# A change to a kernel

A Trainium2 kernel in raw Bass. Each change is traced through the code before it is run; then its result is given, and at the end why.

## The inputs

From the reference program:

~~~python
kernel_name = 'mk_vit_tower_postln_d1_tok_img1024_r4_8a078d'
~~~

The reference program's inputs, by name, type and shape:

~~~text
x: float32 [16, 3, 96, 96]
L0_tok_W: float32 [768, 256]
L0_attn_ln1_g: float32 [256]
L0_attn_ln1_b: float32 [256]
L0_attn_Wqkv: float32 [256, 768]
L0_attn_bqkv: float32 [768]
L0_attn_Wo: float32 [256, 256]
L0_attn_bo: float32 [256]
L0_attn_ln2_g: float32 [256]
L0_attn_ln2_b: float32 [256]
L0_attn_W1: float32 [256, 1024]
L0_attn_b1: float32 [1024]
L0_attn_W2: float32 [1024, 256]
L0_attn_b2: float32 [256]
L0_ffn_W1: float32 [8, 256, 1024]
L0_ffn_b1: float32 [8, 1024]
L0_ffn_W2: float32 [8, 1024, 256]
L0_ffn_b2: float32 [8, 256]
L0_ffn_Wr: float32 [256, 8]
L0_ffn_br: float32 [8]
~~~

## The kernel

This version passes the check below. Parts that the changes do not touch are left out, as marked.

~~~python
from contextlib import ExitStack
import numpy as np
import concourse.bass as bass
from concourse.bass import ds
from concourse import mybir
ALU = mybir.AluOpType
ACT = mybir.ActivationFunctionType
F32 = mybir.dt.float32
BF16 = mybir.dt.bfloat16
I32 = mybir.dt.int32
AX = mybir.AxisListType.X
P = 128
IMGS, SEQ, D, H, HD = 16, 36, 256, 16, 16
TOK = IMGS * SEQ
KT = D // P
TILES = [(t, min(P, TOK - t)) for t in range(0, TOK, P)]
NT = len(TILES)
PATCH_K = 3 * 16 * 16 // P
F = 1024
FT = F // P
E = 8
PAIRS = IMGS // 2
EARLY_IMGS = 2 * P // SEQ // 2 * 2
HG = 3
GROUPS = [(o, min(HG, H - o)) for o in range(0, H, HG)]
VW = HD + 1
HB = 3 * HG
OT_AT = 2 * HB * VW
HO = 2 * HB
CH = P
NCH = (TOK - E) // CH + E
EXP_W = KT * F + FT * D
ROW_W = D + 2
EPS = 1e-5
NEG = -1e30
def const_layout():
    at, out = 0, {}
    for name, w in (("ident", P), ("headmask", 4), ("cos", NT * HD), ("sin", NT * HD), ("before", P), ("ones", P),
                    ("vmask", H * VW), ("causal", 8 * SEQ), ("id64", 64), ("tokno", NT), ("thr", E * NT),
                    ("earlier", E * E), ("chunkno", (NCH + 1) * E), ("slotno", CH), ("eidx", E)):
        out[name] = (at, at + w)
        at += w
    return out, at
def shape_constants():
# ... lines 45 to 47 left out
    def put(name, a):
        lo, hi = lay[name]
        c[:, lo:hi] = np.broadcast_to(a, (P,) + a.shape[1:]).reshape(P, hi - lo)
# ... lines 51 to 64 left out
    put("causal", np.tile(ca, (1, 8)))
    put("id64", (q[:, None] == np.arange(64)[None, :]).astype(np.float32))
    put("tokno", p[:, None] + P * np.arange(NT)[None, :] + 1.0)
    put("thr", np.tile(CH * np.arange(NT), E)[None, :])
# ... lines 69 to 73 left out
def tower(nc, xT_d, tokw_d, wqkv_d, wo_d, w1_d, w2_d, we_d, wr_d, b1_d, rows_d, cols_d, eb_d, const_d, out_d):
    ctx = ExitStack()
    with ctx:
        def sb(name, shape, dt=F32):
            return ctx.enter_context(nc.sbuf_tensor(name, shape, dt))
        def sem(name):
            return ctx.enter_context(nc.semaphore(name))
        lay, cw = const_layout()
        const = sb("const", [P, cw])
        def cst(name):
            return const[:, lay[name][0]:lay[name][1]]
        ident = cst("ident")
        xs_dram = nc.dram_tensor("chunk_rows", [(NCH + 1) * CH, ROW_W], F32, kind="Internal").ap()
        eb_dram = nc.dram_tensor("expert_bias_parts", [3, E * D], BF16, kind="Internal").ap()
        v_dram = nc.dram_tensor("v_scratch", [TOK, D], F32, kind="Internal").ap()
        RES = 2
# ... lines 90 to 92 left out
        def carve(n):
            at[0] += n
            assert at[0] <= (E - RES) * EXP_W
            return early[:, at[0] - n:at[0]]
# ... lines 97 to 115 left out
        res = sb("res", [P, NT, D])
        mid = sb("mid", [P, NT, D])
        pay = sb("pay", [P, NT, ROW_W])
        x2 = carve(NT * D).rearrange("p (i c) -> p i c", i=NT)
# ... lines 120 to 122 left out
        mv = sb("mv", [P, NT, 2])
        nw = sb("nw", [P, 4, NT])
# ... lines 125 to 130 left out
        QTW = TOK + 32
        qT = scr[:, 3584:3584 + KT * QTW].rearrange("p (t n) -> p t n", t=KT)
        pT = scr[:, 4800:4800 + 1536].rearrange("p (b g n) -> p b g n", b=2, g=len(GROUPS))
        on = scr[:, 6336:6336 + 2 * HO * HD].rearrange("p (b n) -> p b n", b=2)
# ... lines 135 to 148 left out
        EBP = E * D // P
# ... lines 150 to 170 left out
        score = [ctx.enter_context(nc.psum_tensor(f"bank{b}{b + 1}", [P, 1024], F32)) for b in (0, 2)]
        bank = [score[b // 2][:, (b % 2) * 512:(b % 2 + 1) * 512] for b in range(4)]
        bank45 = ctx.enter_context(nc.psum_tensor("bank45", [P, 1024], F32))
        bank += [bank45[:, 0:512], bank45[:, 512:1024]]
        bank67 = ctx.enter_context(nc.psum_tensor("bank67", [P, 1024], F32))
# ... lines 176 to 187 left out
        pl = sem("pl")
# ... lines 189 to 211 left out
        oT_mm = sem("oT_mm")
        oT_ready = sem("oT_ready")
        mid_ready = sem("mid_ready")
        wo_mm = sem("wo_mm")
        x2_ready = sem("x2_ready")
        hx_ready = sem("hx_ready")
        up_mm = sem("up_mm")
# ... lines 219 to 225 left out
        eb_rest = sem("eb_rest")
        ebp_out = sem("ebp_out")
        ebr_in = sem("ebr_in")
        zero_ready = sem("zero_ready")
        rows_cleared = sem("rows_cleared")
        bf_ready = sem("bf_ready")
        logit_mm = sem("logit_mm")
        shift_ready = sem("shift_ready")
        expl_ready = sem("expl_ready")
        onehot_ready = sem("onehot_ready")
        rank_mm = sem("rank_mm")
        stat_ready = sem("stat_ready")
        row_ready = sem("row_ready")
        pay_ready = sem("pay_ready")
        meta_ready = sem("meta_ready")
        xs_out = sem("xs_out")
        x0_in = sem("x0_in")
        xe_in = sem("xe_in")
        xeT_mm = sem("xeT_mm")
        xeT_ready = sem("xeT_ready")
        perm_ready = sem("perm_ready")
        b1s_ready = sem("b1s_ready")
        w1s_ready, eup_mm, gh_ready, eh_ready = ([sem(f"{name}{s}") for s in range(2)] for name in
                                                 ("w1s_ready", "eup_mm", "gh_ready", "eh_ready"))
        ey_mm = sem("ey_mm")
        xk_ready = sem("xk_ready")
        y_room = sem("y_room")
        eout_ready = sem("eout_ready")
        store_begun = sem("store_begun")
        eout_room = sem("eout_room")
        estep = [sem(f"estep{j}") for j in range(14)]
        block = ctx.enter_context(nc.Block())
        def inverse_root(eng, link, vh, y, a, b, var):
            link(eng.tensor_scalar(vh, var, EPS, -0.5, ALU.add, ALU.mult))
            link(eng.tensor_scalar(y.bitcast(I32), vh.bitcast(I32), -0.5, float(0x5F3759DF - 0x40400000),
                                   ALU.mult, ALU.add))
            for _ in range(3):
                if y.shape[1] == 1:
                    link(eng.scalar_tensor_tensor(out=b, in0=y, scalar=y, in1=vh, op0=ALU.mult, op1=ALU.mult))
                else:
                    link(eng.tensor_tensor(a, y, y, ALU.mult))
                    link(eng.tensor_tensor(b, a, vh, ALU.mult))
                link(eng.scalar_tensor_tensor(out=y, in0=b, scalar=1.5, in1=y, op0=ALU.add, op1=ALU.mult))
        def chunks_in_use(eng):
            eng.wait_ge(meta_ready, 2)
            return eng.value_load(metai[0:1, NCH + 1:NCH + 2], min_val=1, max_val=NCH)
        @block.sync
        def _(sp):
            for k in range(PATCH_K):
                sp.dma_start(xT[:, k, :], xT_d[:, k, :]).then_inc(xt_in[k], 16)
                sp.dma_start(tokw[:, k, :], tokw_d[:, k, :]).then_inc(xt_in[k], 16)
            sp.dma_start(const[:, :], const_d).then_inc(const_in, 16)
            sp.dma_start(cols[:, :], cols_d).then_inc(const_in, 16)
            sp.dma_start(rows[:, :], rows_d.broadcast_to((P, 5 * D + E))).then_inc(rows_in, 16)
            sp.dma_start(wqkv[:, :, :], wqkv_d).then_inc(wqkv_in, 16)
# ... lines 281 to 290 left out
            for i, (t0, n) in enumerate(TILES):
                sp.wait_ge(vt_ready, i + 1)
                sp.dma_start(v_dram[t0:t0 + n, :], vt[0:n, i, :]).then_inc(vt_out[i], 16)
                if i in (2, NT - 1):
                    part = 0 if i == 2 else 1
                    lo, hi = (0, EARLY_IMGS) if part == 0 else (EARLY_IMGS, IMGS)
                    for t in range(2) if part == 0 else range(2, NT):
                        sp.wait_ge(vt_out[t], 16)
                    for j in range(HG):
                        sp.dma_start(vrep[SEQ * j:SEQ * (j + 1), lo:hi, :],
                                     v_dram.rearrange("(i k) c -> k i c", k=SEQ)[:, lo:hi, :])\
                            .then_inc(vrep_in[part], 16)
            for e in range(RES):
                sp.dma_start(we[:, e * EXP_W:(e + 1) * EXP_W], we_d[e]).then_inc(we_in[e], 16)
            sp.wait_ge(eb_split, 3)
            sp.dma_start(eb_dram.rearrange("s (p c) -> p s c", p=P), ebp[:, :, :]).then_inc(ebp_out, 16)
            sp.wait_ge(av_mm, PAIRS)
            sp.wait_ge(ebp_out, 16)
            for e in range(RES, E - 1):
                sp.dma_start(we[:, e * EXP_W:(e + 1) * EXP_W], we_d[e]).then_inc(we_in[e], 16)
            sp.wait_ge(oT_ready, PAIRS)
            sp.dma_start(ebr, eb_dram).then_inc(ebr_in, 16)
            sp.wait_ge(up_mm, 2 * FT)
# ... lines 314 to 326 left out
        def _(pe):
            def transpose_tile(l, i):
                t0, n = TILES[i]
                b = bank[(1 if l == 2 else 5) + i % 2]
                pe.wait_ge(nrm_ready[l], i + 1)
                if i >= 2:
                    pe.wait_ge(nT_ready[l], i - 1)
                for k in range(KT):
                    last = pe.transpose(b[:, k * P:k * P + n], nrm[l][0:n, i, k * P:(k + 1) * P], ident[0:n, 0:n])
                last.then_inc(nT_mm[l], 1)
            def embed(i, k):
                t0, n = TILES[i]
                last = pe.matmul(bank[i][0:n, 0:D], xT[:, k, t0:t0 + n], tokw[:, k, :],
                                 start=(k == 0), stop=(k == PATCH_K - 1))
                if k == PATCH_K - 1:
                    last.then_inc(tok_mm, 1)
# ... lines 343 to 368 left out
            def project_v(i):
                t0, n = TILES[i]
                dst = bank[6 if i == NT - 1 else 2 * (i % 2) + 1]
                for k in range(KT):
                    last = pe.matmul(dst[0:n, 0:D], nT[:, k, t0:t0 + n], wqkv[:, k, 2 * D:3 * D],
                                     start=(k == 0), stop=(k == KT - 1))
                last.then_inc(v_mm, 1)
            def turn_qk(i):
                t0, n = TILES[i]
                pe.wait_ge(rope_ready, i + 1)
                if i == 0:
                    pe.wait_ge(res_ready, NT)
                else:
                    pe.wait_ge(qT_ready, i)
                    pe.wait_ge(km_ready, i)
                for j, dst in enumerate((bank[4][:, 0:P], bank[4][:, P:2 * P], bank[7][:, 0:P], bank[4][:, 2 * P:3 * P])):
                    last = pe.transpose(dst[:, 0:n], ropec[0:n, i % 2, j * P:(j + 1) * P], ident[0:n, 0:n])
                last.then_inc(qkT_mm, 1)
            transpose_tile(0, 1)
            for i in range(NT):
                project_qk(i)
                if i < NT - 1:
                    project_v(i)
                if i + 2 < NT:
                    transpose_tile(0, i + 2)
                if i >= 1:
                    turn_qk(i - 1)
            def scores(p):
                tiles = -(-min((2 * p + 1) * SEQ + 64, TOK) // P)
                pe.wait_ge(qT_ready, tiles)
                pe.wait_ge(km_ready, tiles)
                if p == 0:
                    pe.wait_ge(mask_ready, 2)
                    pe.wait_ge(qk_ready, NT)
                    pe.wait_ge(vt_ready, NT - 1)
                if p == PAIRS - 1:
                    pe.wait_ge(qpad_ready, 1)
                if p >= 2:
                    pe.wait_ge(dif_ready, p - 1)
                for half in range(2):
                    r = slice(64 * half, 64 * half + 64)
                    for im in range(2):
                        pe.matmul(bank[2 * (p % 2) + half][64 * im:64 * im + 64, 0:8 * SEQ], id64[r, :], caus[r, :],
                                  start=True, stop=False, skip_group_check=True)
                for t in range(KT):
                    for half in range(2):
                        r = slice(64 * half, 64 * half + 64)
                        for im in range(2):
                            q0 = (2 * p + im) * SEQ
                            last = pe.matmul(bank[2 * (p % 2) + half][64 * im:64 * im + 64,
                                                                      t * 4 * SEQ:(t + 1) * 4 * SEQ],
                                             qT[r, t, q0:q0 + 64], km[r, t, :, q0:q0 + SEQ],
                                             start=False, stop=True, skip_group_check=True)
                last.then_inc(score_mm, 1)
            def turn_probs(p):
                pe.wait_ge(prob_ready, p + 1)
                if p >= 1:
                    pe.wait_ge(pT_ready, p)
                else:
                    pe.wait_ge(nT_ready[0], NT)
                    pe.wait_ge(qT_ready, NT)
                    pe.wait_ge(km_ready, NT)
                for g, (o, nh) in enumerate(GROUPS):
                    last = pe.transpose(bank45[0:nh * SEQ, g * P:(g + 1) * P],
                                        prob[:, p % 2, o * SEQ:(o + nh) * SEQ], ident)
                last.then_inc(pT_mm, 1)
            def values(p):
                pe.wait_ge(pT_ready, p + 1)
                pe.wait_ge(vb_ready, p + 2)
                if p == 0:
                    pe.wait_ge(vt_ready, NT)
                if 1 <= p < PAIRS - 1:
                    pe.wait_ge(on_ready, p)
                    pe.wait_ge(oT_ready, p)
                for g, (o, nh) in enumerate(GROUPS):
                    dst = bank[(4 if p == PAIRS - 1 else 6) + g // 3][:, 0:2 * HB * VW].rearrange("p (i n) -> p i n", i=2)
                    last = pe.matmul(dst[:, :, (g % 3) * HG * VW:(g % 3 + 1) * HG * VW], pT[0:nh * SEQ, p % 2, g, :],
                                     vb[0:nh * SEQ, 2 * p:2 * p + 2, o:o + HG, :].rearrange("p i o c -> p i (o c)"),
                                     start=True, stop=True)
                last.then_inc(av_mm, 1)
            def turn_out(p):
                pe.wait_ge(on_ready, p + 1)
                if p == PAIRS - 1:
                    pe.wait_ge(oT_ready, p)
                for k in range(KT):
                    last = pe.transpose(bank[6 + k][:, OT_AT:OT_AT + P], on[:, p % 2, k * P:(k + 1) * P], ident)
                last.then_inc(oT_mm, 1)
            def out_proj(i):
                t0, n = TILES[i]
                if i == 0:
                    pe.wait_ge(mlp_in, 64)
                    pe.wait_ge(dif_ready, PAIRS)
                if i == 3:
                    pe.wait_ge(pT_ready, PAIRS)
                pe.wait_ge(oT_ready, -(-(t0 + n) // (2 * SEQ)))
                for k in range(KT):
                    last = pe.matmul(bank[i][0:n, 0:D], oT[:, k, t0:t0 + n], wo[:, k, :],
                                     start=(k == 0), stop=(k == KT - 1))
                last.then_inc(wo_mm, 1)
            project_v(NT - 1)
            scores(0)
            scores(1)
            turn_qk(NT - 1)
            scores(2)
            turn_probs(0)
            for p in range(2, PAIRS):
                if p >= 3:
                    scores(p)
                    turn_out(p - 3)
                turn_probs(p - 1)
                values(p - 2)
            out_proj(0)
            out_proj(1)
            turn_out(PAIRS - 3)
            turn_probs(PAIRS - 1)
            values(PAIRS - 2)
            values(PAIRS - 1)
            out_proj(2)
            turn_out(PAIRS - 2)
            turn_out(PAIRS - 1)
            out_proj(3)
            for i in range(3):
                transpose_tile(1, i)
            out_proj(4)
            HT = TOK // 2
            half_tiles = [-(-HT * (s + 1) // P) for s in range(2)]
            for s in range(2):
                pe.wait_ge(nT_ready[1], half_tiles[s])
                for j in range(FT):
                    q = s * FT + j
                    if q == 0:
                        pe.wait_ge(x2_ready, NT)
                    if q == FT - 3:
                        for i in range(half_tiles[0], NT):
                            transpose_tile(1, i)
                    if q >= 4:
                        pe.wait_ge(hid_ready, q - 3)
                    for k in range(KT):
                        last = pe.matmul(bank[q % 4][:, 0:HT], w1[:, k, j * P:(j + 1) * P],
                                         nT[:, k, s * HT:(s + 1) * HT], start=(k == 0), stop=(k == KT - 1))
                    last.then_inc(up_mm, 1)
            for i, (t0, n) in enumerate(TILES):
                pe.wait_ge(hid_ready, FT if t0 + n <= HT else 2 * FT)
                if i == 1:
                    pe.wait_ge(nT_ready[1], NT)
                for j in range(FT):
                    last = pe.matmul(bank[(4 + i) % 8][0:n, 0:D], hidT[:, j, t0:t0 + n], w2[:, j, :],
                                     start=(j == 0), stop=(j == FT - 1))
                last.then_inc(down_mm, 1)
            def logits(i):
                t0, n = TILES[i]
                if i == 0:
                    pe.wait_ge(rows_in, 16)
                pe.matmul(bank[3][0:n, i * E:(i + 1) * E], cst("ones")[0:1, 0:n], rows[0:1, 5 * D:],
                          start=True, stop=False)
                pe.wait_ge(nT_ready[2], i + 1)
                for k in range(KT):
                    last = pe.matmul(bank[3][0:n, i * E:(i + 1) * E], nT[:, k, t0:t0 + n], wr[:, k, :],
                                     start=False, stop=(k == KT - 1))
                return last
            transpose_tile(2, 0)
# ... lines 530 to 536 left out
            for i in range(NT + 1):
                for j in range(min(i + 1, NT)):
                    last = pe.matmul(bank[4][:, i * E:(i + 1) * E], beforeb[:, :] if j == i else onesb[:, :],
                                     onehotb[:, j, :], start=(j == 0), stop=(j == min(i, NT - 1)))
            last.then_inc(rank_mm, 1)
            def turn_rows(c):
                pe.wait_ge(xe_in, 16 * c)
                for k in range(KT):
                    last = pe.transpose(bank[5][:, k * P:(k + 1) * P], xe[:, k * P:(k + 1) * P], ident)
                last.then_inc(xeT_mm, 1)
            def expert_up(c, first=False):
                pe.wait_ge(xeT_ready, c + 1)
                for s in range(2):
                    pe.wait_ge(w1s_ready[s], c + 1)
                    if not first:
                        pe.wait_ge(gh_ready[s], c)
                    for j in range(4):
                        for k in range(KT):
                            at = (2 * s + k) * 512 + j * P
                            last = pe.matmul(bank[s][:, j * P:(j + 1) * P], w1s[:, at // D, at % D:at % D + P],
                                             xeT[:, k, :], start=(k == 0), stop=(k == KT - 1))
                    last.then_inc(eup_mm[s], 1)
            def expert_down(done, e, dst=bank[6], last_chunk=False):
                hidden, ready = (gh, gh_ready) if last_chunk else (eh, eh_ready)
                pe.wait_ge(ready[0], done)
                if not last_chunk:
                    pe.wait_ge(y_room, done)
                pe.matmul(dst[:, 0:D], onesb[0:3, :], ebr[:, ds(e * D, D)], start=True, stop=False)
                for j in range(FT):
                    if j == 4:
                        pe.wait_ge(ready[1], done)
                    last = pe.matmul(dst[:, 0:D], hidden[:, j, :], we[:, ds(e * EXP_W + KT * F + j * D, D)],
                                     start=False, stop=(j == FT - 1))
                last.then_inc(ey_mm, 1)
            pe.wait_ge(perm_ready, 1)
# ... lines 572 to 578 left out
            def expert_of(c):
                return pe.value_load(metai[0:1, ds(c, 1)], min_val=0, max_val=E - 1)
            pe.wait_ge(ebr_in, 16)
            for e in range(E):
                pe.wait_ge(we_in[e], 16)
            expert_up(0, first=True)
            turn_rows(1)
            expert_up(1)
            turn_rows(2)
            expert_down(1, expert_of(0))
            with pe.Fori(2, NCH) as c:
                with pe.If(c < n_chunks):
                    expert_up(c)
                    turn_rows(c + 1)
                    expert_down(c, expert_of(c - 1))
            expert_down(n_chunks, expert_of(n_chunks - 1), bank[7], last_chunk=True)
        @block.vector
        def _(v):
            count = [0]
            def link(ins):
                count[0] += 1
                ins.then_inc(dve, 1)
                v.wait_ge(dve, count[0])
            def stats(src, i):
                n = TILES[i][1]
                link(v.bn_stats(bst[0:n, i, :], src[0:n, i, :]))
                v.bn_aggr(mv[0:n, i, :], bst[0:n, i, :]).then_inc(stat_ready, 1)
            seen = [0]
            def normalise(l, src, lo, hi):
                seen[0] += hi - lo
                v.wait_ge(stat_ready, seen[0])
                vh, y, a, b = (nw[:, j, lo:hi] for j in range(4))
                inverse_root(v, link, vh, y, a, b, mv[:, lo:hi, 1])
                for i in range(lo, hi):
                    n = TILES[i][1]
                    v.tensor_scalar(nrm[l][0:n, i, 0:D], src[0:n, i, :], mv[0:n, i, 0:1], nw[0:n, 1, i:i + 1],
                                    ALU.subtract, ALU.mult).then_inc(nrm_ready[l], 1)
            def empty_qk(i):
                n = TILES[i][1]
                v.wait_ge(qk_mm, i + 1)
                if i == 0:
                    v.wait_ge(rows_in, 16)
                if i >= 2:
                    v.wait_ge(ropec_ready, i - 1)
                v.tensor_tensor(qk[0:n, i % 2, :], bank[2 * (i % 2)][0:n, :], rows[0:n, 0:2 * D],
                                ALU.add).then_inc(qk_ready, 1)
            def empty_v(i):
                n = TILES[i][1]
                src = bank[6 if i == NT - 1 else 2 * (i % 2) + 1]
                v.wait_ge(v_mm, i + 1)
                v.tensor_tensor(vt[0:n, i, :], src[0:n, 0:D], rows[0:n, 2 * D:3 * D],
                                ALU.add).then_inc(vt_ready, 1)
            def rotate(i):
                n = TILES[i][1]
                v.wait_ge(qk_ready, i + 1)
                if i >= 2:
                    v.wait_ge(rope_ready, i - 1)
                q4 = qk[0:n, i % 2, :].rearrange("p (h a c) -> p h a c", a=2, c=HD // 2)
                s4 = ropes[0:n, i % 2, :].rearrange("p (h a c) -> p h a c", a=2, c=HD // 2)
                sn = cst("sin")[0:n, i * HD:(i + 1) * HD].rearrange("p (o a c) -> p o a c", o=1, a=2)
                for a in range(2):
                    last = v.tensor_tensor(s4[:, :, a, :], q4[:, :, 1 - a, :],
                                           sn[:, :, a, :].broadcast_to((n, 2 * H, HD // 2)), ALU.mult)
                last.then_inc(ropes_ready, 1)
            def mask_keys(i):
                t0, n = TILES[i]
                v.wait_ge(qkT_mm, i + 1)
                src = bank[7][:, 0:n].rearrange("p (o n) -> p o n", o=1).broadcast_to((P, 4, n))
                hm = cst("headmask").rearrange("p (h o) -> p h o", o=1).broadcast_to((P, 4, n))
                v.tensor_tensor(km[:, 0, :, t0:t0 + n], src, hm, ALU.mult).then_inc(km_ready, 1)
            link(v.memset(mv[:, :, :], 1.0))
            link(v.memset(onehotb[:, :, :], 0.0))
            for lo, hi in ((0, 1), (1, 3), (3, NT)):
                for i in range(lo, hi):
                    v.wait_ge(res_ready, i + 1)
                    stats(res, i)
                normalise(0, res, lo, hi)
            v.wait_ge(const_in, 32)
            for i in range(NT):
                empty_qk(i)
                if i < NT - 1:
                    empty_v(i)
                rotate(i)
                if i >= 1:
                    mask_keys(i - 1)
            empty_v(NT - 1)
            def soft_in(p):
                v.wait_ge(score_mm, p + 1)
                if p >= 2:
                    v.wait_ge(prob_ready, p - 1)
                s4 = score[p % 2][:, :].rearrange("p (b n) -> p b n", b=2)[:, :, 0:8 * SEQ]\
                    .rearrange("p b (h k) -> p b h k", k=SEQ)
                link(v.tensor_reduce(mx[:, p % 2, :].rearrange("p (b h) -> p b h", b=2), s4, AX, ALU.max))
                v.tensor_tensor(dif[:, p % 2, :].rearrange("p (b h k) -> p b h k", b=2, k=SEQ), s4,
                                mx[:, p % 2, :].rearrange("p (b h o) -> p b h o", b=2, o=1)
                                .broadcast_to((P, 2, 8, SEQ)), ALU.subtract).then_inc(dif_ready, 1)
            def soft_out(p):
                v.wait_ge(av_mm, p + 1)
                if p >= 2:
                    v.wait_ge(oT_mm, p - 1)
                o4 = (bank45 if p == PAIRS - 1 else bank67)[:, :].rearrange("p (b n) -> p b n", b=2)[:, :, 0:2 * HB * VW]\
                    .rearrange("p b (i o c) -> p b i o c", i=2, c=VW)
                for im in range(2):
                    r = slice(64 * im, 64 * im + 64)
                    last = v.reciprocal(rinv[r, p % 2, :].rearrange("p (b h) -> p b h", b=2), o4[r, :, im, :, HD])
                link(last)
                for im in range(2):
                    r = slice(64 * im, 64 * im + 64)
                    last = v.tensor_tensor(
                        on[r, p % 2, :].rearrange("p (b o c) -> p b o c", b=2, c=HD), o4[r, :, im, :, 0:HD],
                        rinv[r, p % 2, :].rearrange("p (b h o) -> p b h o", b=2, o=1)
                        .broadcast_to((64, 2, HB, HD)), ALU.mult)
                last.then_inc(on_ready, 1)
            def add_x2(i):
                n = TILES[i][1]
                v.wait_ge(wo_mm, i + 1)
                v.wait_ge(mid_ready, i + 1)
                v.tensor_tensor(x2[0:n, i, :], bank[i][0:n, 0:D], mid[0:n, i, :], ALU.add).then_inc(x2_ready, 1)
                v.wait_ge(x2_ready, i + 1)
                stats(x2, i)
            soft_in(0)
            mask_keys(NT - 1)
            for p in range(1, PAIRS + 2):
                if p < PAIRS:
                    soft_in(p)
                if p == PAIRS:
                    add_x2(0)
                    add_x2(1)
                if p >= 2:
                    soft_out(p - 2)
            add_x2(2)
            normalise(1, x2, 0, 3)
            for i in range(3, NT):
                add_x2(i)
            normalise(1, x2, 3, NT)
            v.wait_ge(rows_cleared, 16)
            for lo, hi in ((0, NT - 2), (NT - 2, NT - 1), (NT - 1, NT)):
                for i in range(lo, hi):
                    n = TILES[i][1]
                    v.wait_ge(down_mm, i + 1)
                    v.wait_ge(hx_ready, i + 1)
                    link(v.tensor_tensor(mid[0:n, i, :], bank[(4 + i) % 8][0:n, 0:D], res[0:n, i, :], ALU.add))
                    stats(mid, i)
                normalise(2, mid, lo, hi)
            lgb = [P, NT, E]
            v.tensor_copy(pay[:, :, D + 1], cst("tokno")).then_inc(pay_ready, 1)
            v.wait_ge(logit_mm, 1)
            full = NT - 1
            last_n = TILES[full][1]
            lgp = bank[3][:, 0:NT * E].rearrange("p (i e) -> p i e", e=E)
            link(v.tensor_reduce(lmax[:, :], lgp, AX, ALU.max))
            top = lmax[:, :].rearrange("p (i o) -> p i o", o=1).broadcast_to(lgb)
            link(v.tensor_tensor(first[:, :, :], lgp, top, ALU.is_equal))
            v.tensor_tensor(lg[:, :, :], lgp, top, ALU.subtract).then_inc(shift_ready, 1)
            eidx = cst("eidx").rearrange("p (o e) -> p o e", o=1).broadcast_to(lgb)
            link(v.scalar_tensor_tensor(out=first[:, :, :], in0=first[:, :, :], scalar=-float(E), in1=eidx,
                                        op0=ALU.mult, op1=ALU.add))
            link(v.tensor_reduce(row[:, :], first[:, :, :], AX, ALU.min))
            chosen = row[:, :].rearrange("p (i o) -> p i o", o=1).broadcast_to(lgb)
# ... lines 738 to 741 left out
            v.wait_ge(expl_ready, 1)
            link(v.tensor_reduce(gate[:, :], lg[:, :, :], AX, ALU.add))
            v.reciprocal(pay[:, :, D], gate[:, :]).then_inc(pay_ready, 1)
            v.wait_ge(rank_mm, 1)
# ... lines 746 to 748 left out
            link(v.tensor_tensor(t5, counts.broadcast_to((P, E, NT)), cst("thr").rearrange("p (e j) -> p e j", e=E),
                                 ALU.is_gt))
            link(v.tensor_reduce(cnt[:, 1, :], t5, AX, ALU.add))
            t8 = tmp[:, 0:E * E].rearrange("p (a b) -> p a b", a=E)
            link(v.tensor_tensor(t8, cnt[:, 1, :].rearrange("p (o e) -> p o e", o=1).broadcast_to((P, E, E)),
                                 cst("earlier").rearrange("p (a b) -> p a b", a=E), ALU.mult))
            link(v.tensor_reduce(cnt[:, 3, :], t8, AX, ALU.add))
            link(v.scalar_tensor_tensor(out=first[:, :, :],
                                        in0=cnt[:, 3, :].rearrange("p (o e) -> p o e", o=1).broadcast_to(lgb),
                                        scalar=float(CH), in1=ranks, op0=ALU.mult, op1=ALU.add))
            link(v.tensor_tensor(first[:, :, :], first[:, :, :], onehot[:, :, :], ALU.mult))
            link(v.tensor_reduce(row[:, :], first[:, :, :], AX, ALU.add))
            v.tensor_copy(rowi[:, :], row[:, :]).then_inc(row_ready, 1)
# ... lines 762 to 769 left out
            link(v.tensor_reduce(meta[:, :], tc, AX, ALU.add))
            v.tensor_scalar(metai[:, 0:NCH + 1], meta[:, :], float(E - 1), None, ALU.min).then_inc(meta_ready, 1)
            v.tensor_copy(metai[:, NCH + 1:NCH + 2], cnt[:, 2, E - 1:E]).then_inc(meta_ready, 1)
            n_chunks = chunks_in_use(v)
            def keep_rows(c):
                v.wait_ge(xeT_mm, c + 1)
                v.tensor_copy(xeT[:, :, :].rearrange("p k n -> p (k n)"), bank[5][:, 0:2 * P]).then_inc(xeT_ready, 1)
                v.tensor_copy(xk[:, ds(((c + 1) % 4) * ROW_W, ROW_W)], xe).then_inc(xk_ready, 1)
            def keep_hidden(done, before=None):
                for s in range(2):
                    v.wait_ge(gh_ready[s], done)
                    if before is not None and s == 0:
                        v.wait_ge(ey_mm, before)
                    v.tensor_copy(eh[:, 4 * s:4 * s + 4, :], gh[:, 4 * s:4 * s + 4, :]).then_inc(eh_ready[s], 1)
            def step(j, done, ins):
                ins.then_inc(estep[j], 1)
                v.wait_ge(estep[j], done)
            def finish(done, b=0):
                kept = (done % 4) * ROW_W
                at_step = [0]
                z, st = ez[b], est[:, b, :]
                def link_step(ins):
                    step(at_step[0], done, ins)
                    at_step[0] += 1
# ... lines 794 to 796 left out
                v.scalar_tensor_tensor(out=z, in0=bank[6 + b][:, 0:D], scalar=xk[:, ds(kept + D, 1)],
                                       in1=xk[:, ds(kept, D)], op0=ALU.mult, op1=ALU.add).then_inc(y_room, 1)
                v.wait_ge(y_room, done + 1)
                link_step(v.bn_stats(st[:, 0:6], z))
# ... lines 801 to 803 left out
                v.scalar_tensor_tensor(out=eti[:, b:b + 1], in0=xk[:, ds(kept + D + 1, 1)], scalar=-1.0,
                                       in1=st[:, 12:13], op0=ALU.add, op1=ALU.add).then_inc(eout_ready, 1)
                v.tensor_scalar(eout[b], z, st[:, 6:7], st[:, 9:10], ALU.subtract, ALU.mult).then_inc(eout_ready, 1)
            v.sem_inc(y_room, 1)
            v.sem_inc(eout_room, 1)
# ... lines 809 to 825 left out
        def _(a):
            def keep_tokens(i):
                n = TILES[i][1]
                a.wait_ge(tok_mm, i + 1)
                a.activation(res[0:n, i, :], bank[i][0:n, 0:D], ACT.Copy).then_inc(res_ready, 1)
            def affine_T(l, i, g, b):
                t0, n = TILES[i]
                a.wait_ge(nT_mm[l], i + 1)
                for k in range(KT):
                    last = a.activation(nT[:, k, t0:t0 + n], bank[5 + i % 2][:, k * P:k * P + n], ACT.Identity,
                                        scale=cols[:, g * KT + k:g * KT + k + 1],
                                        bias=cols[:, b * KT + k:b * KT + k + 1])
                last.then_inc(nT_ready[l], 1)
            def copy_qT(i):
                t0, n = TILES[i]
                a.wait_ge(qkT_mm, i + 1)
                for h in range(4):
                    a.activation(km[:, 1, h, t0:t0 + n], bank[4][:, 2 * P:2 * P + n], ACT.Copy,
                                 scale=cst("headmask")[:, h:h + 1])
                a.activation(qT[:, :, t0:t0 + n], bank[4][:, 0:2 * P].rearrange("p (t n) -> p t n", t=KT)[:, :, 0:n],
                             ACT.Copy).then_inc(qT_ready, 1)
            for i in range(NT - 1):
                keep_tokens(i)
            a.wait_ge(const_in, 32)
            affine_T(0, 0, 0, 1)
            keep_tokens(NT - 1)
            affine_T(0, 1, 0, 1)
            for i in range(NT):
                if i + 2 < NT:
                    affine_T(0, i + 2, 0, 1)
                if i >= 1:
                    copy_qT(i - 1)
            copy_qT(NT - 1)
            def exps(p):
                a.wait_ge(dif_ready, p + 1)
                if p >= 2:
                    a.wait_ge(pT_mm, p - 1)
                a.activation(prob[:, p % 2, :], dif[:, p % 2, :], ACT.Exp, scale=float(HD) ** -0.5)\
                    .then_inc(prob_ready, 1)
            def copy_pT(p):
                a.wait_ge(pT_mm, p + 1)
                if p >= 2:
                    a.wait_ge(av_mm, p - 1)
                full = len(GROUPS) - 1
                a.activation(pT[0:HG * SEQ, p % 2, 0:full, :].rearrange("p g n -> p (g n)"),
                             bank45[0:HG * SEQ, 0:full * P], ACT.Copy)
                nh = GROUPS[full][1]
                a.activation(pT[0:nh * SEQ, p % 2, full, :], bank45[0:nh * SEQ, full * P:(full + 1) * P],
                             ACT.Copy).then_inc(pT_ready, 1)
            def copy_oT(p):
                a.wait_ge(oT_mm, p + 1)
                src = bank67[:, :].rearrange("p (t n) -> p t n", t=KT)[:, :, OT_AT:OT_AT + P]\
                    .rearrange("p t (i q) -> p t i q", i=2)[:, :, :, 0:SEQ]
                dst = oT[:, :, 2 * p * SEQ:(2 * p + 2) * SEQ].rearrange("p t (i q) -> p t i q", i=2)
                a.activation(dst, src, ACT.Copy).then_inc(oT_ready, 1)
            for p in range(PAIRS + 3):
                if p >= 3:
                    copy_oT(p - 3)
                if 2 <= p <= PAIRS:
                    copy_pT(p - 1)
                if p < PAIRS:
                    exps(p)
                if p == 1:
                    copy_pT(0)
            HT = TOK // 2
# ... lines 891 to 910 left out
            def stage(s, e):
                a.activation(w1s[:, 4 * s:4 * s + 4, :].rearrange("p k n -> p (k n)"),
                             we[:, ds(e * EXP_W + s * KT * 512, KT * 512)], ACT.Copy).then_inc(w1s_ready[s], 1)
            def stage_bias(e):
                a.activation(b1s[:, :], b1[:, ds(e * FT, FT)], ACT.Copy).then_inc(b1s_ready, 1)
# ... lines 916 to 929 left out
            def expert_of(c):
                return a.value_load(metai[0:1, ds(c, 1)], min_val=0, max_val=E - 1)
# ... lines 932 to 936 left out
            stage_bias(expert_of(0))
            gelu(0, True)
            with a.Fori(1, NCH) as c:
                with a.If(c < n_chunks):
                    gelu(c, False)
        @block.gpsimd
        def _(g):
            g.memset(zero, 0.0).then_inc(zero_ready, 1)
            g.wait_ge(const_in, 32)
            g.tensor_copy(beforeb[:, :], cst("before")).then_inc(bf_ready, 1)
            g.tensor_copy(onesb[:, :], cst("ones")).then_inc(bf_ready, 1)
            g.tensor_copy(caus[:, :], cst("causal")).then_inc(mask_ready, 1)
            g.tensor_copy(id64[:, :], cst("id64")).then_inc(mask_ready, 1)
            g.memset(qT[:, :, TOK:QTW], 0.0).then_inc(qpad_ready, 1)
            for i, (t0, n) in enumerate(TILES):
                g.wait_ge(qk_ready, i + 1)
                if i >= 2:
                    g.wait_ge(qkT_mm, i - 1)
                cs = cst("cos")[0:n, i * HD:(i + 1) * HD].rearrange("p (o c) -> p o c", o=1).broadcast_to((n, 2 * H, HD))
                g.tensor_tensor(ropec[0:n, i % 2, :].rearrange("p (h c) -> p h c", c=HD),
                                qk[0:n, i % 2, :].rearrange("p (h c) -> p h c", c=HD), cs, ALU.mult)\
                    .then_inc(ropec_ready, 1)
                g.wait_ge(ropec_ready, i + 1)
                g.wait_ge(ropes_ready, i + 1)
                g.tensor_tensor(ropec[0:n, i % 2, :], ropec[0:n, i % 2, :], ropes[0:n, i % 2, :],
                                ALU.add).then_inc(rope_ready, 1)
            R = HG * SEQ
            vm = cst("vmask")[0:R, :].rearrange("p (i o c) -> p i o c", i=1, c=VW)
            g.tensor_copy(vb[0:R, :, 0:H, HD], vm[:, :, :, HD].broadcast_to((R, IMGS, H)))
            g.memset(vb[0:R, :, H:HO, 0:HD], 0.0)
            g.memset(vb[0:R, :, H:HO, HD], 1.0).then_inc(vb_ready, 1)
            for p in range(PAIRS):
                if p == 0:
                    g.wait_ge(vrep_in[0], 16 * HG)
                if 2 * p == EARLY_IMGS:
                    g.wait_ge(vrep_in[1], 16 * HG)
                src = vrep[0:R, 2 * p:2 * p + 2, :].rearrange("p i (o c) -> p i o c", c=HD)
                g.tensor_tensor(vb[0:R, 2 * p:2 * p + 2, 0:H, 0:HD], src, vm[:, :, :, 0:HD].broadcast_to((R, 2, H, HD)), ALU.mult)\
                    .then_inc(vb_ready, 1)
            g.wait_ge(eb_in, 16)
            for s in range(3):
                g.tensor_copy(ebp[:, s, :], ebf[:, s, :]).then_inc(eb_split, 1)
                g.wait_ge(eb_split, s + 1)
                if s < 2:
                    g.tensor_tensor(ebf[:, s + 1, :], ebf[:, s, :], ebp[:, s, :], ALU.subtract).then_inc(eb_rest, 1)
                    g.wait_ge(eb_rest, s + 1)
            for i, (t0, n) in enumerate(TILES):
                g.wait_ge(res_ready, i + 1)
                g.tensor_tensor(mid[0:n, i, :], res[0:n, i, :], rows[0:n, 3 * D:4 * D], ALU.add).then_inc(mid_ready, 1)
            for i, (t0, n) in enumerate(TILES):
                g.wait_ge(x2_ready, i + 1)
                g.tensor_tensor(res[0:n, i, :], res[0:n, i, :], x2[0:n, i, :], ALU.add).then_inc(pl, 1)
                g.wait_ge(pl, i + 1)
                g.tensor_tensor(res[0:n, i, :], res[0:n, i, :], rows[0:n, 4 * D:5 * D], ALU.add).then_inc(hx_ready, 1)
            g.wait_ge(row_ready, 1)
            g.wait_ge(pay_ready, 2)
            g.wait_ge(rows_cleared, 16)
            for i, (t0, n) in enumerate(TILES):
                g.indirect_dma_start(xs_dram, bass.IndirectOffsetOnAxis(rowi[0:n, i:i + 1], 0), pay[0:n, i, :], None)\
                    .then_inc(xs_out, 16)
            n_chunks = chunks_in_use(g)
            def store(done, b=0):
                g.wait_ge(eout_ready, 2 * done)
                g.sem_inc(store_begun, 1)
                g.indirect_dma_start(out_d, bass.IndirectOffsetOnAxis(eti[:, b:b + 1], 0), eout[b], None,
                                     bounds_check=TOK - 1, oob_is_err=False).then_inc(out_st, 16)
                if b == 0:
                    g.wait_ge(out_st, 16 * done)
                    g.sem_inc(eout_room, 1)
            store(1)
            with g.Fori(2, NCH + 1) as c:
# ... lines 1008 to 1013 left out
def kernel(x, L0_tok_W, L0_attn_ln1_g, L0_attn_ln1_b, L0_attn_Wqkv, L0_attn_bqkv, L0_attn_Wo, L0_attn_bo,
# ... lines 1015 to 1018 left out
    def on_partitions(w):
        w = np.asarray(w)
        return w.reshape(-1, P, w.shape[-1]).transpose(1, 0, 2)
    heads = [t * 8 + half * 4 + h4 for half in range(2) for t in range(2) for h4 in range(4)]
    slot_cols = np.concatenate([np.arange(h * HD, (h + 1) * HD) for h in heads])
# ... lines 1024 to 1042 left out
    args = [nc.dram_tensor(k + "_in", a.shape, F32, kind="ExternalInput").ap() for k, a in arrays.items()]
    out = nc.dram_tensor("out", (TOK, D), F32, kind="ExternalOutput").ap()
# ... lines 1045 to 1048 left out
~~~

## The check

Each version is built for the chip and then run in the instruction-level simulator with its race detector on. The run must end, and the outputs must be finite and agree with the reference within bounds. A version can fail by a data race, a semaphore race, a deadlock, NaN or inf, wrong values, a read of memory that it has not written, or a refusal by the build. The simulator fills memory that was never written with NaN and refuses most reads of bytes that still belong to an earlier tile.

## Change 1, to the kernel above

~~~diff
--- before.py
+++ after.py
@@ -235,6 +235,7 @@
         onehot_ready = sem("onehot_ready")
         rank_mm = sem("rank_mm")
         stat_ready = sem("stat_ready")
+        root_ready = sem("root_ready")
         row_ready = sem("row_ready")
         pay_ready = sem("pay_ready")
         meta_ready = sem("meta_ready")
@@ -391,8 +392,8 @@
                     project_v(i)
                 if i + 2 < NT:
                     transpose_tile(0, i + 2)
-                if i >= 1:
-                    turn_qk(i - 1)
+                if i >= 2:
+                    turn_qk(i - 2)
             def scores(p):
                 tiles = -(-min((2 * p + 1) * SEQ + 64, TOK) // P)
                 pe.wait_ge(qT_ready, tiles)
@@ -466,6 +467,7 @@
                                      start=(k == 0), stop=(k == KT - 1))
                 last.then_inc(wo_mm, 1)
             project_v(NT - 1)
+            turn_qk(NT - 2)
             scores(0)
             scores(1)
             turn_qk(NT - 1)
@@ -486,18 +488,19 @@
             out_proj(2)
             turn_out(PAIRS - 2)
             turn_out(PAIRS - 1)
+            for i in range(2):
+                transpose_tile(1, i)
             out_proj(3)
-            for i in range(3):
-                transpose_tile(1, i)
             out_proj(4)
+            transpose_tile(1, 2)
             HT = TOK // 2
             half_tiles = [-(-HT * (s + 1) // P) for s in range(2)]
             for s in range(2):
                 pe.wait_ge(nT_ready[1], half_tiles[s])
                 for j in range(FT):
                     q = s * FT + j
-                    if q == 0:
-                        pe.wait_ge(x2_ready, NT)
+                    if q < 4:
+                        pe.wait_ge(x2_ready, q + 1)
                     if q == FT - 3:
                         for i in range(half_tiles[0], NT):
                             transpose_tile(1, i)
@@ -509,6 +512,8 @@
                     last.then_inc(up_mm, 1)
             for i, (t0, n) in enumerate(TILES):
                 pe.wait_ge(hid_ready, FT if t0 + n <= HT else 2 * FT)
+                if i == 0:
+                    pe.wait_ge(x2_ready, NT)
                 if i == 1:
                     pe.wait_ge(nT_ready[1], NT)
                 for j in range(FT):
@@ -604,11 +609,14 @@
                 link(v.bn_stats(bst[0:n, i, :], src[0:n, i, :]))
                 v.bn_aggr(mv[0:n, i, :], bst[0:n, i, :]).then_inc(stat_ready, 1)
             seen = [0]
-            def normalise(l, src, lo, hi):
+            def normalise(l, src, lo, hi, by_pool=0):
                 seen[0] += hi - lo
-                v.wait_ge(stat_ready, seen[0])
-                vh, y, a, b = (nw[:, j, lo:hi] for j in range(4))
-                inverse_root(v, link, vh, y, a, b, mv[:, lo:hi, 1])
+                if by_pool:
+                    v.wait_ge(root_ready, by_pool)
+                else:
+                    v.wait_ge(stat_ready, seen[0])
+                    vh, y, a, b = (nw[:, j, lo:hi] for j in range(4))
+                    inverse_root(v, link, vh, y, a, b, mv[:, lo:hi, 1])
                 for i in range(lo, hi):
                     n = TILES[i][1]
                     v.tensor_scalar(nrm[l][0:n, i, 0:D], src[0:n, i, :], mv[0:n, i, 0:1], nw[0:n, 1, i:i + 1],
@@ -652,16 +660,22 @@
                 for i in range(lo, hi):
                     v.wait_ge(res_ready, i + 1)
                     stats(res, i)
-                normalise(0, res, lo, hi)
+                if lo < 3:
+                    normalise(0, res, lo, hi)
             v.wait_ge(const_in, 32)
             for i in range(NT):
                 empty_qk(i)
+                if i == 0:
+                    rotate(i)
+                    normalise(0, res, 3, NT, by_pool=1)
                 if i < NT - 1:
                     empty_v(i)
-                rotate(i)
-                if i >= 1:
-                    mask_keys(i - 1)
+                if i > 0:
+                    rotate(i)
+                if i >= 2:
+                    mask_keys(i - 2)
             empty_v(NT - 1)
+            mask_keys(NT - 2)
             def soft_in(p):
                 v.wait_ge(score_mm, p + 1)
                 if p >= 2:
@@ -706,8 +720,9 @@
                     add_x2(1)
                 if p >= 2:
                     soft_out(p - 2)
+            normalise(1, x2, 0, 2, by_pool=2)
             add_x2(2)
-            normalise(1, x2, 0, 3)
+            normalise(1, x2, 2, 3)
             for i in range(3, NT):
                 add_x2(i)
             normalise(1, x2, 3, NT)
@@ -719,7 +734,9 @@
                     v.wait_ge(hx_ready, i + 1)
                     link(v.tensor_tensor(mid[0:n, i, :], bank[(4 + i) % 8][0:n, 0:D], res[0:n, i, :], ALU.add))
                     stats(mid, i)
-                normalise(2, mid, lo, hi)
+                if lo != NT - 2:
+                    normalise(2, mid, lo, hi)
+            normalise(2, mid, NT - 2, NT - 1, by_pool=3)
             lgb = [P, NT, E]
             v.tensor_copy(pay[:, :, D + 1], cst("tokno")).then_inc(pay_ready, 1)
             v.wait_ge(logit_mm, 1)
@@ -853,8 +870,9 @@
             for i in range(NT):
                 if i + 2 < NT:
                     affine_T(0, i + 2, 0, 1)
-                if i >= 1:
-                    copy_qT(i - 1)
+                if i >= 2:
+                    copy_qT(i - 2)
+            copy_qT(NT - 2)
             copy_qT(NT - 1)
             def exps(p):
                 a.wait_ge(dif_ready, p + 1)
@@ -948,6 +966,17 @@
             g.tensor_copy(caus[:, :], cst("causal")).then_inc(mask_ready, 1)
             g.tensor_copy(id64[:, :], cst("id64")).then_inc(mask_ready, 1)
             g.memset(qT[:, :, TOK:QTW], 0.0).then_inc(qpad_ready, 1)
+            count = [0]
+            def link(ins):
+                count[0] += 1
+                ins.then_inc(pl, 1)
+                g.wait_ge(pl, count[0])
+            def roots(lo, hi, stats):
+                g.wait_ge(stat_ready, stats)
+                vh, y, a, b = (nw[:, j, lo:hi] for j in range(4))
+                inverse_root(g, link, vh, y, a, b, mv[:, lo:hi, 1])
+                g.sem_inc(root_ready, 1)
+            roots(3, NT, NT)
             for i, (t0, n) in enumerate(TILES):
                 g.wait_ge(qk_ready, i + 1)
                 if i >= 2:
@@ -983,11 +1012,12 @@
             for i, (t0, n) in enumerate(TILES):
                 g.wait_ge(res_ready, i + 1)
                 g.tensor_tensor(mid[0:n, i, :], res[0:n, i, :], rows[0:n, 3 * D:4 * D], ALU.add).then_inc(mid_ready, 1)
+            roots(0, 2, NT + 2)
             for i, (t0, n) in enumerate(TILES):
                 g.wait_ge(x2_ready, i + 1)
-                g.tensor_tensor(res[0:n, i, :], res[0:n, i, :], x2[0:n, i, :], ALU.add).then_inc(pl, 1)
-                g.wait_ge(pl, i + 1)
+                link(g.tensor_tensor(res[0:n, i, :], res[0:n, i, :], x2[0:n, i, :], ALU.add))
                 g.tensor_tensor(res[0:n, i, :], res[0:n, i, :], rows[0:n, 4 * D:5 * D], ALU.add).then_inc(hx_ready, 1)
+            roots(NT - 2, NT - 1, 3 * NT - 1)
             g.wait_ge(row_ready, 1)
             g.wait_ge(pay_ready, 2)
             g.wait_ge(rows_cleared, 16)
~~~

### Trace

1. Hunks in order.
 - New semaphore `root_ready`.
 - PE loop: `turn_qk(i - 2)` replaces `turn_qk(i - 1)`; `turn_qk(NT - 2)` comes after `project_v(NT - 1)` (banks 4, 7; `qkT_mm`).
 - PE tail: `transpose_tile(1, 0)` and `(1, 1)` move ahead of `out_proj(3)`; `(1, 2)` follows `out_proj(4)` (banks 5, 6).
 - MLP: `x2_ready` waits become `q + 1` for q < 4, plus NT before the first down projection.
 - `normalise` gains `by_pool`, which waits on `root_ready` instead of computing roots.
 - Vector, layer 0: tiles 3 to 4 use Pool roots; `rotate` and `mask_keys` are reordered.
 - Vector, layer 1: split 0:2 by Pool, then 2:3.
 - Vector, layer 2: tile 3 deferred, `by_pool=3`.
 - ACT: `copy_qT` one trip later.
 - Pool: a `link` on `pl`, `roots(3, NT, NT)`, `roots(0, 2, NT + 2)`, `roots(NT - 2, NT - 1, 3 * NT - 1)`.

2. Constants: TOK = 576, so NT = 5, with tile sizes 128 four times and then 64; PAIRS = 8. `nw` columns are tile indices.

3. Can the delayed `turn_qk` deadlock? Pool at tile i waits for `qkT_mm >= i - 1`, which `turn_qk(i - 2)` supplies.
 - PE issues that after `project_qk(i)`. It needs `rope_ready >= i - 1`, `qT_ready >= i - 2` and `km_ready >= i - 2`.
 - At i = 2, `turn_qk(0)` needs rope 1 and `res_ready` 5.
 - At i = 4, `turn_qk(2)` needs rope 3 and km 2; km 2 is `mask_keys(1)`, at Vector trip 3.
 - Vector trip 4 runs `rotate(4)`, which needs rope 3, then `mask_keys(2)`, which needs `qkT_mm` 3. `empty_v(4)` needs `project_v(4)`, issued before `turn_qk(3)`. `mask_keys(3)` then meets `qkT_mm` 4.
 No cycle shows in the printed lines; the body of `project_qk` is left out.

4. ACT follows suit: `copy_qT(i - 2)` at trips 2 to 4 gives tiles 0 to 2, then NT - 2 = 3 and 4. Each tile is copied once, in order, matching the `qT_ready` counts.

5. Layer 0 roots: Pool waits `stat_ready >= 5`, then writes `nw` columns 3:5. Vector's own roots use columns 0:1 and 1:3, so the bytes are disjoint. Vector reads columns 3:5 after `root_ready >= 1`. `g.sem_inc(root_ready, 1)` comes after the last `link`, whose `g.wait_ge(pl, count[0])` proves completion. This closes.

6. Layer 1 roots: `stat_ready >= 7` means the `bn_aggr` of x2 tiles 0 and 1. Earlier reads of columns 0:2 precede these on Vector's FIFO queue. Vector then waits `root_ready >= 2`. This closes too.

7. Do the counts in `seen` still match `stat_ready`? Increments of `stat_ready`: 5 in layer 0, 10 after layer 1, then 11 to 15 for mid tiles 0 to 4.
 - Layer 0: `normalise` adds 1, 2, then 2 through Pool: seen 5.
 - Layer 1: 2 through Pool gives 7; tile 2 gives 8, where `add_x2(2)` made `stat_ready` 8; tiles 3, 4 give 10.
 - Layer 2, first group 0:3: seen 13, stat 13. Correct.
 - Second group 3:4: `stats(mid, 3)` makes stat 14; `if lo != NT - 2` skips `normalise`, so seen stays 13.
 - Third group 4:5: `stats(mid, 4)` makes stat 15, and `normalise(2, mid, 4, 5)` sets seen to 14 and waits `stat_ready >= 14`.
 Tile 3's `bn_aggr` alone meets that wait. Tile 4's is the fifteenth.

8. What depends on the missing count? `v.bn_aggr(mv[0:n, i, :], ...)` for i = 4 is followed directly by `inverse_root`, whose first instruction is `eng.tensor_scalar(vh, var, EPS, -0.5, ...)` with var = `mv[:, 4:5, 1]`. The `link` inside `stats` is on `bn_stats`, before the aggregate; `inverse_root`'s first `link` waits only after its own read. The Trainium skill states, on its VectorE page, that the pipeline drain does not make a same-engine read-after-write safe without a semaphore, and that a small statistic used by the next op was read stale. So write and read of `mv` for tile 4 are unordered, on every schedule.

9. The moved transposes: what did `out_proj(3)` order before them? Its wait is `oT_ready >= ceil(512 / 72)` = 8, so all `copy_oT` reads were finished before layer 1 transposes. Now `transpose_tile(1, 1)` comes first and writes `bank[6][:, 0:256]`. Its waits are `nrm_ready[1] >= 2` only.
 - `turn_out(7)` waited `oT_ready >= 7`, so `copy_oT(6)` is done.
 - `copy_oT(7)` reads columns within 306:434 of banks 6 and 7 once `oT_mm` reaches 8.
 - `nrm_ready[1]` comes from Vector after `soft_out(7)`, `root_ready` 2 and the tile scaling; none waits for `oT_ready` 8.
 So ACT's read of bank 6 and PE's write to bank 6 have no order. The Trainium skill's PSUM page says that two engines on one bank and quadrant collide even at disjoint columns. `values` itself waits on `oT_ready`, though its columns are disjoint from the turned outputs. `transpose_tile(1, 0)` uses bank 5, whose `soft_out(7)` reads precede `nrm_ready` on Vector; that one is clear.

10. `transpose_tile(1, 2)` after `out_proj(4)` writes bank 5 with `nT_ready[1] >= 1`, so tile 0's ACT read is done. `out_proj(4)` touches bank 4, which Vector's `soft_out(7)` read earlier; PE waited on `on_ready` 8 in `turn_out(7)`. Clear.

11. MLP waits: bank q in 0..3 was read by `add_x2(q)`, closed by `x2_ready >= q + 1`. Bank 4 is first reused by the down projection, closed by `x2_ready >= NT`.

12. Pool operands: `nw` and `mv` are SBUF, so the PSUM ban does not touch them. Whether `scalar_tensor_tensor` is accepted on Pool, the Trainium skill does not say; `inverse_root` takes the engine as a parameter. `roots(3, 4, 14)` waits on tile 3's `bn_aggr` and writes column 3, disjoint from Vector's column 4. `pl` has one owner with an increasing count. Nothing more here.

13. Weighing: the transposes' bank 6 conflict is met first in program time, and the short `stat_ready` count leaves the tile 4 `mv` read unordered on every schedule. Both are unordered accesses, the `mv` pair to the same bytes, the other to one bank and quadrant at disjoint columns. The forecast is a data race; the residual doubt is a build refusal of the Pool operation.

Verdict before the run: it fails with a data race (chance of passing: 4 in 100).

### Result

The version was refused by the build.

~~~text
ValueError: I-2125: Engine Pool is invalid for TensorScalarPtr instruction. Must be DVE. A scalar_tensor_tensor runs only on the Vector engine (DVE), and the compiler refuses the program. Use nc.vector.scalar_tensor_tensor
  line 960, in tower: @block.gpsimd
  line 979, in _: roots(3, NT, NT)
  line 977, in roots: inverse_root(g, link, vh, y, a, b, mv[:, lo:hi, 1])
  line 269, in inverse_root: link(eng.scalar_tensor_tensor(out=y, in0=b, scalar=1.5, in1=y, op0=ALU.add, op1=ALU.mult))
~~~

## Trying a fix

The build refuses `scalar_tensor_tensor` on Pool. `roots(3, NT, NT)` passes `g` to `inverse_root`, whose closing Newton line uses it; `roots(NT - 2, NT - 1, 3 * NT - 1)` would also meet it in the one-column branch. Step 12 left this open. A repair that keeps these roots on Pool can give Pool the same arithmetic in `tensor_scalar` and `tensor_tensor`, leaving Vector's form alone. Two races of steps 7 to 9 remain: PE needs `oT_ready` 8 before writing bank 6, and tile 4 needs `stat_ready` 15. The trace missed a third: tile 4 is normalised before tile 3, so the fourth `nrm_ready[2]` admits `transpose_tile(2, 3)` before tile 3 is written. Calling tile 3's `normalise` just before tile 4's cures order and count together, since `seen` becomes 14, then 15.

~~~diff
--- before.py
+++ after.py
@@ -257,15 +257,19 @@
         estep = [sem(f"estep{j}") for j in range(14)]
         block = ctx.enter_context(nc.Block())
-        def inverse_root(eng, link, vh, y, a, b, var):
+        def inverse_root(eng, link, vh, y, a, b, var, fused=True):
             link(eng.tensor_scalar(vh, var, EPS, -0.5, ALU.add, ALU.mult))
             link(eng.tensor_scalar(y.bitcast(I32), vh.bitcast(I32), -0.5, float(0x5F3759DF - 0x40400000),
                                    ALU.mult, ALU.add))
             for _ in range(3):
-                if y.shape[1] == 1:
+                if fused and y.shape[1] == 1:
                     link(eng.scalar_tensor_tensor(out=b, in0=y, scalar=y, in1=vh, op0=ALU.mult, op1=ALU.mult))
                 else:
                     link(eng.tensor_tensor(a, y, y, ALU.mult))
                     link(eng.tensor_tensor(b, a, vh, ALU.mult))
-                link(eng.scalar_tensor_tensor(out=y, in0=b, scalar=1.5, in1=y, op0=ALU.add, op1=ALU.mult))
+                if fused:
+                    link(eng.scalar_tensor_tensor(out=y, in0=b, scalar=1.5, in1=y, op0=ALU.add, op1=ALU.mult))
+                else:
+                    link(eng.tensor_scalar(b, b, 1.5, None, ALU.add))
+                    link(eng.tensor_tensor(y, b, y, ALU.mult))
         def chunks_in_use(eng):
             eng.wait_ge(meta_ready, 2)
@@ -489,4 +493,5 @@
             turn_out(PAIRS - 2)
             turn_out(PAIRS - 1)
+            pe.wait_ge(oT_ready, PAIRS)
             for i in range(2):
                 transpose_tile(1, i)
@@ -735,7 +740,8 @@
                     link(v.tensor_tensor(mid[0:n, i, :], bank[(4 + i) % 8][0:n, 0:D], res[0:n, i, :], ALU.add))
                     stats(mid, i)
+                if lo == NT - 1:
+                    normalise(2, mid, NT - 2, NT - 1, by_pool=3)
                 if lo != NT - 2:
                     normalise(2, mid, lo, hi)
-            normalise(2, mid, NT - 2, NT - 1, by_pool=3)
             lgb = [P, NT, E]
             v.tensor_copy(pay[:, :, D + 1], cst("tokno")).then_inc(pay_ready, 1)
@@ -975,5 +981,5 @@
                 g.wait_ge(stat_ready, stats)
                 vh, y, a, b = (nw[:, j, lo:hi] for j in range(4))
-                inverse_root(g, link, vh, y, a, b, mv[:, lo:hi, 1])
+                inverse_root(g, link, vh, y, a, b, mv[:, lo:hi, 1], fused=False)
                 g.sem_inc(root_ready, 1)
             roots(3, NT, NT)
~~~

Pool now issues only `tensor_scalar` and `tensor_tensor` in `roots`, each linked through `pl`, so the refusal should go. The new `oT_ready` wait needs only `copy_oT(7)`, whose transposes PE has already issued, so it cannot cycle. Tile 3 waits for `root_ready` 3, which Pool supplies after `stat_ready` 14. The main risk is storage: layer 1's earlier normalised tiles may share bytes with attention buffers in left-out lines. Passing is more likely than not. Chance of passing: 77 in 100.

The patched version passed the check.

The run confirms that the refusal is gone and that the patched version passes the check; it was not run on a chip. The patch cures the fault and keeps Pool's three root calls. No run tested the two ordering hunks alone, and the third race assumes a call order of `transpose_tile(2, i)` that left-out lines hold. The new wait also holds back `transpose_tile(1, 0)`, which uses bank 5; tile 4's roots on Vector now follow Pool's for tile 3.

## Why change 1 failed

The rule that decides is the build's own: a `scalar_tensor_tensor` runs only on the Vector engine. In the passing kernel the printed caller, `normalise`, hands `inverse_root` the engine `v`, and the printed Pool code issues no such instruction, so these lines were protected by their caller. The formula `(b + 1.5) * y` can be written without the refused instruction.

On a chip. The build refuses this version, so no program exists and nothing reaches a chip.

The trace in hindsight. Step 12 was the wrong step. It met the operation and let "`inverse_root` takes the engine as a parameter" stand as reassurance. A parameter shows nothing about legality: in the passing kernel the printed caller passes `v`, and the printed Pool compute uses `memset`, `tensor_copy` and `tensor_tensor`. Step 13 then ranked races above a refusal, though a refusal comes before any run.

Steps 7 and 8 (`seen` one short) and step 9 (bank 6 against `copy_oT(7)`) hold on the printed code, but the failing version never ran, so no run showed either race. The patched version orders both places.

Step 1 noted that tile 3 was deferred, but no step drew the consequence: tile 4 was normalised first, while `transpose_tile` waits only for a count of `i + 1`. A count says how many tiles are ready, and names a tile only while they are normalised in index order.

To carry over. When a change hands a helper a different engine, check every instruction in the helper, on the branch the new shapes take, against what that engine accepts, before tracing any semaphore. An unresolved legality question ranks ahead of races, because the build comes first.
